# A change to a kernel

A Trainium2 kernel in raw Bass. Each change is traced through the code before it is run; then its result is given, and at the end why.

## The inputs

From the reference program:

~~~python
kernel_name = 'mk_xattn_ffn_d4_seqx_r8_a664a6'
~~~

The reference program's inputs, by name, type and shape:

~~~text
x: float32 [8, 128, 128]
ctx_1024: float32 [8, 128, 128]
mask_Bx1xSxS2_bk0: bool [8, 1, 128, 128]
L0_xattn_Wq: float32 [128, 128]
L0_xattn_Wk: float32 [128, 128]
L0_xattn_Wv: float32 [128, 128]
L0_xattn_Wo: float32 [128, 128]
L0_ffn_Ws: float32 [128, 8]
L0_ffn_bs: float32 [8]
L0_ffn_W1: float32 [8, 128, 512]
L0_ffn_b1: float32 [8, 512]
L0_ffn_W2: float32 [8, 512, 128]
L0_ffn_b2: float32 [8, 128]
L1_xattn_W_q: float32 [128, 128]
L1_xattn_W_k: float32 [128, 128]
L1_xattn_W_v: float32 [128, 128]
L1_xattn_W_proj: float32 [128, 128]
L1_xattn_b_proj: float32 [128]
L1_ffn_w_gate: float32 [384, 128]
L1_ffn_w_up: float32 [384, 128]
L1_ffn_w_down: float32 [128, 384]
L2_xattn_Wq: float32 [128, 128]
L2_xattn_bq: float32 [128]
L2_xattn_Wkv: float32 [128, 256]
L2_xattn_bkv: float32 [256]
L2_xattn_Wo: float32 [128, 128]
L2_xattn_bo: float32 [128]
L2_ffn_centroids: float32 [8, 128]
L2_ffn_ln_g: float32 [8, 128]
L2_ffn_ln_b: float32 [8, 128]
L2_ffn_W1: float32 [8, 128, 512]
L2_ffn_b1: float32 [8, 512]
L2_ffn_W2: float32 [8, 512, 128]
L2_ffn_b2: float32 [8, 128]
L3_xattn_Wq: float32 [16, 128, 8]
L3_xattn_bq: float32 [16, 8]
L3_xattn_Wk: float32 [16, 128, 8]
L3_xattn_bk: float32 [16, 8]
L3_xattn_Wv: float32 [16, 128, 8]
L3_xattn_bv: float32 [16, 8]
L3_xattn_Wo: float32 [128, 128]
L3_xattn_bo: float32 [128]
L3_ffn_routers: float32 [4, 128, 16]
L3_ffn_W1: float32 [16, 128, 512]
L3_ffn_W2: float32 [16, 512, 128]
~~~

## The kernel

This version passes the check below. Parts that the changes do not touch are left out, as marked.

~~~python
import concourse.bass as bass
from concourse import mybir
from contextlib import ExitStack
F32 = mybir.dt.float32
BF16 = mybir.dt.bfloat16
I32 = mybir.dt.int32
U32 = mybir.dt.uint32
U8 = mybir.dt.uint8
ALU = mybir.AluOpType
ACT = mybir.ActivationFunctionType
AX = mybir.AxisListType
P = 128
B = 8
# ... lines 14 to 16 left out
HC = 8
HV = 4
# ... lines 19 to 23 left out
QC = QF // P
# ... lines 25 to 33 left out
ORDER = [g for n in range(GS) for g in (n, GS + 2 * n, GS + 2 * n + 1)]
ORDER8 = ORDER[0:3 * (E8 * SB // P)] + list(range(GS + 2 * (E8 * SB // P), NG))
CAP = 128
RW = P + 4
PAD_ID = B * P
OLD = [B, NG, NG, NG]
# ... lines 40 to 45 stand in the diff
MAGIC = 1.5 * 2.0 ** 23
QMAX = 32767.0
WMAX = 7.0
# ... lines 49 to 64 left out
        self.before, self.par = before, par
# ... lines 66 to 74 left out
def build(nc, a, out):
    ctx = ExitStack()
    with ctx:
        def sb(name, shape, dt=F32):
            return ctx.enter_context(nc.sbuf_tensor(name, shape, dt))
        sems = {}
        def S(name):
            if name not in sems:
                sems[name] = ctx.enter_context(nc.semaphore(name))
            return sems[name]
# ... lines 85 to 97 left out
        scr = sb("scr", [P, 3 * QC * B * P])
        PT = [scr[:, 0:2048].rearrange("p (c n) -> p c n", c=2), scr[:, 6144:8192].rearrange("p (c n) -> p c n", c=2)]
        QT = scr[:, 2048:4096].rearrange("p (c b q) -> p c b q", c=2, b=B)
        Km = scr[:, 4096:6144].rearrange("p (u c v k) -> p u c v k", u=KB, c=2, v=2)
# ... lines 102 to 107 stand in the diff
        prest = scr[:, 8896:8896 + B * E8].rearrange("p (e b) -> p e b", e=E8)
        ties = scr[:, 8960:8960 + 3 * B * E8].rearrange("p (n b e) -> p n b e", n=3, b=B)
        brow = scr[0:2 * 8, 4096:4096 + P].rearrange("p (h r) -> p h r", h=HC)
# ... lines 111 to 119 stand in the diff
        wv = sb("wv", [P, 4, D])
        wo = sb("wo", [P, 4, D])
        bcol = sb("bcol", [P, 8, 2])
# ... lines 123 to 125 left out
        identb = sb("identb", [P, P], BF16)
# ... lines 127 to 129 left out
        hmask = sb("hmask", [P, HC])
        hmask4 = sb("hmask4", [P, HV])
        hmask2 = sb("hmask2", [P, 2])
        ind = sb("ind", [P, 2, 2, HC * P], BF16)
# ... lines 134 to 136 left out
        mv = sb("mv", [P, B, 2])
        rstd = sb("rstd", [P, B])
# ... lines 139 to 146 left out
        nbd = scr[:, 8320:8320 + GD * (FC + 1) * NS].rearrange("p (q c u) -> p q c u", q=GD, c=FC + 1)
# ... lines 148 to 165 left out
        iot = scr[:, 8448:8448 + P].bitcast(I32)
# ... lines 167 to 174 left out
        jcmp = scr[0:1, 7040:7040 + NB * E16].rearrange("p (j e) -> p j e", j=NB)
# ... lines 176 to 186 left out
        hb = sb("hb", [P, F])
        oU = hb
        hs = sb("hs", [P, F])
# ... lines 190 to 195 stand in the diff
        enough = sb("enough", [P, 1], BF16)
        idx = sb("idx", [P, E8], I32)
        idxf = sb("idxf", [P, E8])
        rv = sb("rv", [P, E8])
        xn2 = scr[:, 2048:3072].rearrange("p (b d) -> p b d", b=B)
        toki = scr[:, 0:B * P].bitcast(I32)
        tokf = scr[:, 1024:1024 + B * P]
        oh = scr[:, 2048:4096].rearrange("p (a t) -> p a t", a=2)
        ohT = scr[0:E8, 1024:1024 + B * P]
# ... lines 205 to 208 left out
        W1d = [KTf[:, 0:2 * F], KTf[:, 2 * F:4 * F], scr[:, 7296:7296 + 2 * F],
               b2r[:, :, :].rearrange("p e d -> p (e d)")]
        W2d = [b1r[:, 2 * n:2 * n + 2, :].rearrange("p u f -> p (u f)") for n in range(4)]
        xsg = scr[:, 0:1024].rearrange("p (a d) -> p a d", a=XG)
        ysg = scr[:, 1024:1024 + NG * D].rearrange("p (a d) -> p a d", a=NG)
        yt = scr[:, 3072:4096].rearrange("p (b d) -> p b d", b=B)
        lane1 = scr[:, 4096:4608].bitcast(BF16).rearrange("p (b s) -> p b s", b=B)
        hsg = scr[:, 4608:5632].rearrange("p (a f) -> p a f", a=2)
        hTg = scr[:, 5632:6656].rearrange("p (a f) -> p a f", a=2)
        group1 = scr[:, 6656:6656 + B * NG // 2].bitcast(BF16).rearrange("p (b g) -> p b g", b=B)
        tokg = scr[:, 6720:6720 + B * NG].bitcast(BF16).rearrange("p (b n g) -> p b n g", b=B, n=2)
        rows = scr[:, 0:NG * RW].rearrange("p (g c) -> p g c", g=NG)
        lanen = scr[:, 1600:2368].bitcast(BF16).rearrange("p (b s) -> p b s", b=NG)
        groupn = scr[:, 2368:2440].bitcast(BF16).rearrange("p (b g) -> p b g", b=NG)
        fromg = scr[:, 2440:2584].bitcast(BF16).rearrange("p (b n g) -> p b n g", b=NG, n=2)
        wg = scr[:, 2584:2800].bitcast(BF16).rearrange("p (b g n) -> p b g n", b=NG, n=3)
# ... lines 225 to 246 left out
        QG, QU, QV = (scr[:, QC * B * P * n:QC * B * P * (n + 1)].rearrange("p (c t) -> p c t", c=QC) for n in range(3))
# ... lines 248 to 250 left out
        psum = ctx.enter_context(nc.psum_tensor("psum", [P, 8, 512], F32))
        bank = [psum[:, n, :] for n in range(8)]
# ... lines 253 to 259 left out
        WU = 4
        def pair(u):
            return psum[:, u:u + 2, :].rearrange("p a n -> p (a n)")
        PAD = [("wq", 0, 0), ("wk", 0, 1), ("wq", 2, 2), ("wk", 2, 3), ("wq", 3, 4), ("wk", 3, 5)]
# ... lines 264 to 273 stand in the diff
            for i in tiles:
                for c in range(2):
                    pool.wait_ge(S("k_copied"), 4 * L + 2 * (i // 4) + c + 1)
# ... lines 277 to 281 left out
        def act_xnT(act, m):
            for n in range(2):
                act.wait_ge(S("xnT_ps"), 2 * m + n + 1)
                act.activation(xnT[:, 512 * n:512 * n + 512], bank[n], ACT.Copy).then_inc(S("xnT_copied"), 1)
        def act_attention(act, L):
            n0 = B * L
            def copies(dst, src_sem, done, row, which):
                for n in which:
                    h, c = n // 2, n % 2
                    act.wait_ge(S(src_sem), 4 * L + n + 1)
                    act.activation(dst[:, c, 4 * h:4 * h + 4, :].rearrange("p b k -> p (b k)"), bank[4 + n],
                                   ACT.Identity, bias=bcol[:, row, c:c + 1]).then_inc(S(done), 1)
            def exp(i, c):
# ... lines 295 to 297 left out
                act.activation(PT[i % 2][:, c, :], pair(WU), ACT.Exp, scale=SCALE
                               ).then_inc(S(f"exp{c}"), 1)
            def copy_oU(i):
# ... lines 301 to 303 left out
                act.activation(oU[:, :], bank[6], ACT.Copy).then_inc(S("oU_copied"), 1)
            def copy_oT(i):
                act.wait_ge(S("oT_ps"), n0 + i + 1)
                act.activation(oT[:, :], outs(i)[:, 0:P], ACT.Copy).then_inc(S("oT_copied"), 1)
            copies(KT, "k_ps", "k_copied", 4 + L, range(4))
            for n in range(2):
                act.wait_ge(S("xnT_ps"), 2 * XT[L] + n + 1)
                act.activation(xnT[:, 512 * n:512 * n + 512], bank[6 * n], ACT.Copy).then_inc(S("xnT_copied"), 1)
                copies(QT, "q_ps", "q_copied", L, range(2 * n, 2 * n + 2))
            for i in range(B + 2):
                if 1 < i < B:
                    copy_oT(i - 2)
                if i < B:
                    exp(i, 0)
# ... lines 318 to 321 left out
                if i < B:
                    exp(i, 1)
        def tile_stats(dve, tiles, src):
            for b in tiles:
                last = dve.bn_stats(stats[:, b, :], src[:, b, :])
            return last
        def part_variance(dve, link, n, i, last):
            link(dve, last)
            for b in PARTS[n][i]:
                last = dve.bn_aggr(mv[:, b, :], stats[:, b, :])
            last.then_inc(S("var_ready"), 1)
        def normalise_tiles(dve, n, i, src, dst, tiles):
            dve.wait_ge(S("rstd_ready"), part(n, i))
            for b in tiles:
                dve.tensor_scalar(dst[:, b, :], src[:, b, :], mv[:, b, 0:1], rstd[:, b:b + 1],
                                  ALU.subtract, ALU.mult).then_inc(S("xn_ready"), 1)
        def sum_and_normalise(dve, link, n, add):
            for i, tiles in enumerate(HALVES):
                add(i)
                part_variance(dve, link, n, i, tile_stats(dve, tiles, x))
            for i, tiles in enumerate(HALVES):
                normalise_tiles(dve, n, i, x, xn, tiles)
        def dve_values(dve, L):
            if L > 0:
                dve.wait_ge(S("ld_bo"), 16 * 5)
            for n in range(2):
# ... lines 348 to 350 left out
                if L in VB:
                    for b in range(4):
                        last = dve.tensor_tensor(dst[:, b], src[:, b],
                                                 bv[:, VB[L], :].rearrange("p (h d) -> p h d", h=H), ALU.add)
                else:
                    last = dve.tensor_copy(dst, src)
            last.then_inc(S("v_copied"), 1)
        def dve_attention(dve, link, L):
# ... lines 359 to 372 left out
            def zeros(i, c):
                dve.wait_ge(S(f"scores{c}"), n0 + i + 1)
                dve.tensor_scalar(ind[:, i % 2, c, :], pair(2 * c), 0.0, FILL, ALU.is_equal, ALU.mult
                                  ).then_inc(S(f"zeros{c}"), 1)
            def maxima(i, c):
                dve.wait_ge(S(f"masked{c}" if L == 0 else f"scores{c}"), n0 + i + 1)
                dve.tensor_reduce(Mp[:, HC * c:HC * c + HC, DH:DH + 1],
                                  pair(2 * c).rearrange("p (j k) -> p j k", j=HC), AX.X, ALU.max, negate=True
                                  ).then_inc(S(f"max{c}"), 1)
            def residual(i):
                dve.wait_ge(S("proj_ps"), n0 + i + 1)
                xi = x[:, i, :]
                ins = dve.tensor_tensor(xi, xi, outs(i)[:, P:2 * P], ALU.add)
                if L in OB:
# ... lines 387 to 402 stand in the diff
            maxima(0, 0)
            maxima(0, 1)
            shifted_queries(0)
            if L == 0:
                zeros(1, 0)
# ... lines 408 to 418 stand in the diff
                    else:
                        maxima(i + 1, 1)
                if i >= B:
                    dve.wait_ge(S("x_res"), n0 + i - 2)
                    last = tile_stats(dve, [i - 3], x)
                if i == B:
                    part_variance(dve, link, n, 0, last)
                    normalise(B - 1)
                if i == B + 1:
# ... lines 428 to 435 stand in the diff
                    shifted_queries(i + 1)
                if 2 < i < B:
                    dve.wait_ge(S("x_res"), n0 + i - 2)
                    last = tile_stats(dve, [i - 3], x)
                if i + 2 < B and L == 0:
# ... lines 441 to 448 stand in the diff
            part_variance(dve, link, n, 1, tile_stats(dve, [B - 1], x))
            normalise_tiles(dve, n, 1, x, xn, PARTS[n][1])
        def unread(pe, b, n):
            for _ in range(n):
                pe.matmul(bank[b], identb[:, :], spareb, start=True, stop=True)
        def unread_beside(pe, n):
            for _ in range(n):
                pe.matmul(bank[6][:, 256:512], identb[:, :], spareb[:, 0:256], start=False, stop=True, skip_group_check=True)
# ... lines 457 to 463 left out
                    ins.then_inc(S("xnT_ps"), 1)
        def pe_attention(pe, L):
# ... lines 466 to 472 stand in the diff
                pe.wait_ge(S("b2_folded"), 1)
            if L == 3:
                pe.wait_ge(S("y_ready"), M0.nb + M1.nb)
                pe.wait_ge(S("hT_copied"), M0.nb + M1.nb)
            def project(w, src, n):
                h, c = n // 2, n % 2
                return pe.matmul(bank[4 + n], w[:, L, HC * c:HC * c + HC, :].rearrange("p h r -> p (h r)"),
                                 src[:, 512 * h:512 * h + 512], start=True, stop=True)
            def phase(p, n):
                i, c = p // 2, p % 2
                j, d = (p - 3) // 2, (p - 3) % 2
                scoring, weighing = i < B, 0 <= j < B
                if n == 0:
# ... lines 486 to 489 left out
                    if weighing and d == 0:
# ... lines 491 to 493 left out
                    if weighing and d == 1:
# ... lines 495 to 497 left out
                if scoring:
                    for s in (n, n + 2):
                        rows = slice(32 * s, 32 * s + 32)
                        ins = pe.matmul(bank[2 * c + s // 2][:, 2 * P * n:2 * P * n + 2 * P], QT[rows, c, i, :],
                                        Km[rows, i % KB, c, :, :].rearrange("p v k -> p (v k)"),
                                        start=n == 0, stop=L > 1, skip_group_check=True)
                    if n == 1 and L != 1:
                        ins.then_inc(S(f"scores{c}"), 1)
                if weighing:
                    for v in range(2):
                        for s in (1 - n, 3 - n):
# ... lines 509 to 516 stand in the diff
                    return
                if scoring and L == 1:
                    for r in range(2):
                        ins = pe.matmul(bank[2 * c + r].rearrange("p (j k) -> p j k", j=4), identb[:, :],
# ... lines 521 to 531 stand in the diff
                pe.wait_ge(S(f"zeros{c}"), i + 1)
                for r in range(2):
                    ins = pe.matmul(bank[2 * c + r], identb[:, :], ind[:, i % 2, c, 512 * r:512 * r + 512],
                                    start=False, stop=True, skip_group_check=True)
                ins.then_inc(S(f"masked{c}"), 1)
            def turn_maxima(i):
                for c in range(2):
                    pe.wait_ge(S(f"max{c}"), n0 + i + 1)
                if i > 2:
                    pe.wait_ge(S("x_res"), n0 + i - 2)
                for c in range(2):
# ... lines 543 to 552 stand in the diff
                    h = HC * c + j
                    p, g = 32 * (h % 4), h // 4
                    ins = pe.matmul(bank[6][p:p + DH + 1, P * g:P * g + P], Va[:, i, h, :],
                                    PT[i % 2][:, c, P * j:P * j + P], start=True, stop=True)
# ... lines 557 to 640 left out
                    unread(pe, 7, 2)
                if i > 0:
                    turn_outputs(i - 1)
# ... lines 644 to 650 stand in the diff
            unread(pe, 0, 4)
            out_transpose(B - 1)
            unread(pe, 0, 2)
            out_project(B - 1)
            unread(pe, 0, 3)
        def steps(nb, first, last, step):
            for j in range(first, last):
                step(j, j % 2, lambda d, j=j: 0 <= j + d < nb)
        def expert(eng, m, j):
            return j
        def pe_blocks(pe, m, pick):
# ... lines 662 to 680 left out
            def combine(j, p):
                pe.wait_ge(S("y_ready"), n0 + j + 1)
                for b in range(B):
                    ins = pe.matmul(bank[6 + b // 4][:, P * (b % 4):P * (b % 4) + P], oh[:, p, P * b:P * b + P],
                                    ys[:, p, :], start=False, stop=True, skip_group_check=True)
# ... lines 686 to 695 left out
            def step(j, p, ok):
# ... lines 697 to 709 left out
        def act_blocks(act, m):
# ... lines 711 to 716 left out
            def step(j, p, ok):
# ... lines 718 to 720 left out
        def dve_blocks(dve, link, m, hots, chosen):
# ... lines 722 to 732 left out
            def hidden(j):
                e = expert(dve, m, j)
                dve.wait_ge(S("h_ps"), n0 + j + 1)
                bias = b1r[:, bass.ds(e, 1), :].rearrange("p a f -> p (a f)")
                if due(n0 + j):
                    dve.wait_ge(S("h_ready"), n0 + j)
                dve.tensor_tensor(hb[:, :], bank[1], bias, ALU.add).then_inc(S("hb_ready"), 1)
            def outputs(j, p):
                e = expert(dve, m, j)
                bias = b2r[:, e, :]
# ... lines 743 to 748 left out
                dve.tensor_tensor(ys[:, p, :], bank[3][:, 0:D], bias, ALU.add).then_inc(S("y_ready"), 1)
            def step(j, p, ok):
# ... lines 751 to 762 left out
            steps(m.nb, -1, m.nb + 1, step)
# ... lines 764 to 784 left out
        def dve_softmax(dve, link, k, E, bias=None):
            v = lambda t: t[:, 0:B * E].rearrange("p (b e) -> p b e", b=B)
            dve.wait_ge(S("logits"), k.logits + 1)
            if bias is None:
                link(dve, dve.tensor_copy(lg[:, 0:B * E], bank[4][:, 0:B * E]))
            else:
                link(dve, dve.tensor_tensor(v(lg), v(bank[4]), bias.unsqueeze(1).to_broadcast([P, B, E]), ALU.add))
            link(dve, dve.tensor_reduce(r1[:, 0:B].unsqueeze(2), v(lg), AX.X, ALU.max))
            dve.tensor_tensor(v(lg), v(lg), r1[:, 0:B].unsqueeze(2).to_broadcast([P, B, E]), ALU.subtract
                              ).then_inc(S("logits_shifted"), 1)
            dve.wait_ge(S("logits_exp"), k.exps + 1)
            link(dve, dve.tensor_reduce(r1[:, 0:B].unsqueeze(2), v(lt), AX.X, ALU.add))
# ... lines 797 to 802 left out
        def pe_choice(pe):
            pe_xnT(pe, 1, "xn_ready", B)
            unread(pe, 5, 3)
            pe_logits(pe, M0, rw[:, 0, :], E8)
            pe_later_weights(pe)
            pe.wait_ge(S("probs"), 1)
# ... lines 809 to 820 stand in the diff
                pe.matmul(bank[4][:, 64 + r:65 + r], same[:, :], enough[:, :], start=True, stop=True
                          ).then_inc(S("digit_ps"), 1)
# ... lines 823 to 829 stand in the diff
            def pick(e):
                pe.wait_ge(S("pick_step"), e + 3)
                if e > 1:
# ... lines 833 to 842 left out
            pe_blocks(pe, M0, pick)
        def dve_choice(dve, link):
            dve_softmax(dve, link, M0, E8, bs8[:, :]).then_inc(S("probs"), 1)
# ... lines 846 to 873 stand in the diff
            limits = bank[4][:, P:2 * P].rearrange("p (e k) -> p e k", e=E8)[:, :, 0].unsqueeze(1).to_broadcast([P, B, E8])
            dve.tensor_tensor(over[:, :, 0, :], prob1, limits, ALU.is_gt)
            dve.tensor_tensor(over[:, :, 1, :], prob1, limits, ALU.is_equal).then_inc(S("pick_step"), 1)
            dve.wait_ge(S("pick_ps"), 2)
            ahead = bank[5][:, 0:P].rearrange("p (b g e) -> p b g e", b=B, g=2)
            link(dve, dve.tensor_scalar(c1[:, 0:E8], bank[5][:, 256:256 + E8], -1.0, float(CAP), ALU.mult, ALU.add))
# ... lines 880 to 886 left out
            def hots(e):
                for b in range(B):
                    ins = dve.tensor_scalar(hot[:, e, b, :], lanes[:, :], ties[:, 2, b, e:e + 1], None, ALU.is_equal)
                ins.then_inc(S("pick_step"), 1)
            def chosen(e):
                c = bank[5 - e % 2][:, 320 + 5 * e:325 + 5 * e]
                dve.wait_ge(S("pick_ps"), e + 3)
                dve.tensor_reduce(idxf[:, e:e + 1], c[:, 0:2], AX.X, ALU.add)
                dve.tensor_reduce(rv[:, e:e + 1], c[:, 2:5], AX.X, ALU.add)
# ... lines 896 to 907 left out
            sum_and_normalise(dve, link, XL[1], add)
        def pool_choice(pool, link):
            def gather(j):
                p = j % 2
                if due(j - 1):
# ... lines 913 to 920 stand in the diff
                             ).then_inc(S("tokens_numbered"), 1)
            pool.tensor_scalar(tv[:, :, :, 0], blank[:, 0, 0:B].unsqueeze(1).to_broadcast([P, E8, B]), float(B * P), None,
                               ALU.subtract)
# ... lines 924 to 927 left out
            link(pool, pool.tensor_tensor(prest, p, tv[:, :, :, 2], ALU.subtract))
            link(pool, pool.tensor_copy(tv[:, :, :, 3], prest))
            link(pool, pool.tensor_tensor(prest, prest, tv[:, :, :, 3], ALU.subtract))
# ... lines 931 to 935 left out
        def dve_quantised_weights(dve, link):
# ... lines 937 to 940 left out
            link(dve, dve.tensor_reduce(wsc[:, :].unsqueeze(2), v, AX.X, ALU.max, apply_absolute_value=True))
# ... lines 942 to 945 left out
            link(dve, dve.tensor_scalar(flat, flat, MAGIC, MAGIC, ALU.add, ALU.subtract))
            dve.tensor_tensor(v, v, wide(wsc), ALU.mult).then_inc(S("wq4"), 1)
        def pe_later_weights(pe):
# ... lines 949 to 951 left out
            ins.then_inc(S("late_ps"), 1)
# ... lines 953 to 955 left out
            ins.then_inc(S("late_ps"), 1)
            pe.wait_ge(S("wq4"), 1)
            pe.wait_ge(S("xnT_copied"), 4)
            for n in range(3):
                for t in range(QC):
                    ins = pe.transpose(bank[[0, 1, 5][n]][:, P * t:P * t + P], wqr[:, n, P * t:P * t + P], ident[:, :])
                ins.then_inc(S("late_ps"), 1)
        def act_later_weights(act):
            act.wait_ge(S("late_ps"), 1)
            for n, dst in enumerate((wq[:, 1, :, 0:DH], wk[:, 1, :, 0:DH])):
                act.activation(dst, bank[2][:, P * n:P * n + P].rearrange("p (h d) -> p h d", h=H), ACT.Copy)
            act.activation(wv[:, 1, :], bank[2][:, 2 * P:3 * P], ACT.Copy)
            act.activation(wo[:, 1, :], bank[2][:, 3 * P:4 * P], ACT.Copy).then_inc(S("late_copied"), 1)
            act.wait_ge(S("late_ps"), 2)
            act.activation(lnT[:, :, :].rearrange("p n e -> p (n e)"), bank[3][:, 0:2 * E8], ACT.Copy)
            act.activation(nb1[:, FC, :], bank[3][:, 0:E8], ACT.Copy)
            act.activation(rw[:, 1, :], bank[3][:, 2 * E8:3 * E8], ACT.Copy).then_inc(S("late_copied"), 1)
# ... lines 973 to 981 stand in the diff
            if unit is not None:
                link(dve, dve.tensor_scalar(am[:, 4:5], unit, 1.0 / QMAX, None, ALU.mult))
            dst = scale_of(k)
            dve.wait_ge(S("max_all_ps"), k + 1)
            link(dve, dve.tensor_reduce(am[:, 5:6], bank[7][:, 0:P], AX.X, ALU.max))
# ... lines 987 to 999 left out
        def dve_quantised(dve, link):
# ... lines 1001 to 1003 left out
            dve.tensor_reduce(am[:, 6:7], xn[:, :, :].rearrange("p b d -> p (b d)"), AX.X, ALU.max,
# ... lines 1005 to 1009 left out
            dve.tensor_scalar(h0, h0, MAGIC, None, ALU.subtract).then_inc(S("xnT_copied"), 1)
            dve.wait_ge(S("act_scaled"), 1)
            dve.tensor_scalar(h1, h1, MAGIC, None, ALU.subtract).then_inc(S("xnT_copied"), 1)
            def row_max_products(which):
                for n in range(6):
                    dve.wait_ge(S("gu_ps"), 6 * which + n + 1)
                    c, k, h = GU[n] if which == 0 else GU[n // 2 + 3 * (n % 2)]
                    last = dve.tensor_reduce(rs[:, n:n + 1], bank[k], AX.X, ALU.max, apply_absolute_value=True)
                link(dve, last)
                dve.tensor_reduce(am[:, 6:7], rs[:, 0:6], AX.X, ALU.max).then_inc(S("row_max"), 1)
            row_max_products(0)
            qg = dve_scale(dve, link, 1, qx[:, 0:1])
            for c in range(2):
                dve.tensor_scalar(QG[:, c, :].rearrange("p (h n) -> p h n", h=2), psum[:, PAIRS[c], :], qg[:, 1:2], MAGIC,
# ... lines 1024 to 1026 left out
            for c in range(QC):
# ... lines 1028 to 1030 left out
                link(dve, dve.scalar_tensor_tensor(v, v, MAGIC, QG[:, c, :], ALU.subtract, ALU.mult))
                last = dve.tensor_reduce(rs[:, c:c + 1], v, AX.X, ALU.max, apply_absolute_value=True)
            link(dve, last)
            dve.tensor_reduce(am[:, 6:7], rs[:, 0:QC], AX.X, ALU.max).then_inc(S("row_max"), 1)
            link(dve, dve.tensor_scalar(rs[:, 8:9], qg[:, 0:1], 2.0 ** -16, None, ALU.mult))
            qv = dve_scale(dve, link, 3, rs[:, 8:9])
            for c in range(QC):
# ... lines 1038 to 1045 left out
                last = dve.tensor_reduce(rs[:, c:c + 1], v, AX.X, ALU.max, apply_absolute_value=True)
            link(dve, last)
            dve.tensor_reduce(am[:, 6:7], rs[:, 0:QC], AX.X, ALU.max).then_inc(S("row_max"), 1)
            link(dve, dve.tensor_tensor(rs[:, 9:10], qv[:, 0:1], qu[:, 0:1], ALU.mult))
            qw = dve_scale(dve, link, 4, rs[:, 9:10])
            for c in range(2):
                v = QV[:, c, :]
                link(dve, dve.tensor_scalar(v, v, qw[:, 1:2], MAGIC, ALU.mult, ALU.add))
                dve.tensor_scalar(v, v, MAGIC, None, ALU.subtract).then_inc(S("o_whole"), 1)
# ... lines 1055 to 1060 left out
        def act_quantised(act):
# ... lines 1062 to 1069 left out
            act.activation(QG[:, 2, :].rearrange("p (h n) -> p h n", h=2), psum[:, PAIRS[2], :], ACT.Identity,
                           scale=qg[:, 1:2], bias=magic).then_inc(S("gate2_taken"), 1)
            act.wait_ge(S("gate_taken"), 1)
            act.activation(QG[:, 0, :], QG[:, 0, :], ACT.Identity, bias=unmagic).then_inc(S("act_step"), 1)
            for c in range(QC):
# ... lines 1075 to 1078 left out
                act.activation(QV[:, c, :], QG[:, c, :], ACT.Sigmoid, scale=qg[:, 0:1]).then_inc(S("act_step"), 1)
# ... lines 1080 to 1083 left out
            for c in range(QC):
                act.activation(QU[:, c, :].rearrange("p (h n) -> p h n", h=2), psum[:, PAIRS[c], :], ACT.Identity,
                               scale=scale_of(2)[:, 1:2], bias=magic).then_inc(S("up_taken"), 1)
            b1p = bank[6][:, 0:FC * E8].rearrange("p (c e) -> p c e", c=FC)
            act.wait_ge(S("b1_folded_ps"), 1)
            act.activation(b1rows, bank[6][0:E8, :], ACT.Copy).then_inc(S("b1_copied"), 1)
# ... lines 1090 to 1092 left out
            act.activation(b1z[:, :, :, E8 - 1], b1p, ACT.Copy).then_inc(S("b1_copied"), 1)
# ... lines 1094 to 1100 left out
            act.activation(QV[:, 2, :], QV[:, 2, :], ACT.Identity, bias=unmagic).then_inc(S("act_scaled"), 1)
            act.wait_ge(S("b2_folded_ps"), 1)
            act.activation(b2p[:, :], bank[6][0:E8, P:P + D], ACT.Copy).then_inc(S("b2_folded"), 1)
        def pool_quantised(pool):
# ... lines 1105 to 1108 left out
            for c in range(1, QC):
                pool.wait_ge(S("gate_taken" if c == 1 else "gate2_taken"), 2 if c == 1 else 1)
                pool.tensor_scalar(QG[:, c, :], QG[:, c, :], MAGIC, None, ALU.subtract).then_inc(S("gate_whole"), 1)
            for c in range(QC):
                pool.wait_ge(S("up_taken"), c + 1)
                pool.tensor_scalar(QU[:, c, :], QU[:, c, :], MAGIC, None, ALU.subtract).then_inc(S("up_whole"), 1)
        def pe_quantised(pe):
# ... lines 1116 to 1150 left out
            pe.wait_ge(S("late_copied"), 5)
# ... lines 1152 to 1175 left out
            for c in range(QC):
# ... lines 1177 to 1180 left out
                for b in range(B):
                    ins = pe.matmul(bank[b // 4][:, P * (b % 4):P * (b % 4) + P], QV[:, c, P * b:P * b + P],
                                    wqT[:, 2, P * c:P * c + P], start=c == 0 and b % 4 == 0, stop=c == QC - 1,
                                    skip_group_check=True)
# ... lines 1185 to 1224 left out
        def sp_rows(sp, li):
            for g in range(NG):
                sp.wait_ge(S("y_ready"), chain_group(li, g) + 1)
                sp.dma_start(rows_to[li][P * g:P * g + P, :], rows[:, g, :]).then_inc(S("rows_stored"), 16)
# ... lines 1229 to 1250 left out
        def act_routed(act):
            act_xnT(act, M1.xt)
            for n in range(2):
                act.wait_ge(S("ohT_ps"), n + 1)
                act.activation(ohT[:, 512 * n:512 * n + 512], bank[6 + n][0:E8, :], ACT.Copy).then_inc(S("ohT_copied"), 1)
            for n, dst in enumerate((hs, hT)):
                act.wait_ge(S("bias_ps"), n + 1)
                act.activation(dst[:, :], bank[6 + n], ACT.Copy).then_inc(S("bias_copied"), 1)
            act.wait_ge(S("ld_e2"), 16 * (1 + FC))
            def hidden(g):
# ... lines 1261 to 1264 left out
                act.activation(hsg[:, g % 2, :], bank[1 + g % 2], ACT.Copy).then_inc(S("h_ready"), 1)
            def outputs(g):
                act.wait_ge(S("y_ps"), chain_group(-1, g) + 1)
                act.activation(ysg[:, g, :], bank[[5, 7][g % 2]][:, 0:D], ACT.Copy).then_inc(S("y_ready"), 1)
            act_steps(act, -1, hidden, outputs)
        def act_layer(act, li):
# ... lines 1271 to 1285 left out
            def outputs(g):
# ... lines 1287 to 1289 left out
                act.activation(rows[:, g, 0:D], bank[[5, 7][g % 2]][:, 0:D], ACT.Copy,
                               scale=wslot[:, ORDER[g]:ORDER[g] + 1]).then_inc(S("y_ready"), 1)
            act_steps(act, li, hidden, outputs)
        def pool_routed(pool):
# ... lines 1294 to 1317 left out
            for n, bias in enumerate((hs, hT)):
                pool.wait_ge(S("bias_copied"), n + 1)
                xv = flat(x[:, 4 * n:4 * n + 4, :])
                pool.tensor_tensor(xv, xv, bias[:, :], ALU.add).then_inc(S("x_plus"), 1)
# ... lines 1322 to 1492 left out
        def dve_layer(dve, link, li):
# ... lines 1494 to 1513 left out
            if li == 0:
                last = dve_choose(dve, link, li, 0, range(B))
            else:
# ... lines 1517 to 1519 left out
                last = dve_choose(dve, link, li, 1, range(FIRST, NG))
            last.then_inc(S("onehot"), 1)
# ... lines 1522 to 1535 left out
            with nc.allow_low_precision(reason="the sum of two whole numbers, written as a row's number"):
                dve.tensor_reduce(rowi[:, :].unsqueeze(2), bank[4][:, 256:256 + 2 * NG].rearrange("p (n g) -> p g n", n=2),
                                  AX.X, ALU.add).then_inc(S("rowi_ready"), 1)
# ... lines 1539 to 1657 left out
        def pe_layer(pe, li):
# ... lines 1659 to 1661 left out
            def turn_rows(g):
                n = chain_group(li, g)
                pe.wait_ge(S("y_ready"), n + 1)
                pe.transpose(bank[[5, 7][g % 2]][:, P:2 * P], rows[:, g, 0:D], ident[:, :]).then_inc(S("yT_ps"), 1)
# ... lines 1666 to 1747 left out
        def _(sp):
# ... lines 1749 to 1763 left out
            sp.dma_start(mask8[:, :, :], a["mask_Bx1xSxS2_bk0"].rearrange("b a q k -> q (a b) k")
                         ).then_inc(S("ld_mask"), 16)
# ... lines 1766 to 1806 left out
            sp.wait_ge(S("late_ps"), 5)
# ... lines 1808 to 1828 left out
        def _(pool):
# ... lines 1830 to 1850 left out
            pool_rstd(pool, link, XL[0], 0)
            link(pool, pool.affine_select(out=hmask[:, :], in_=hmask[:, :], compare_op=ALU.is_ge, fill=0.0, base=0,
                                          pattern=[[-ROWS, HC]], channel_multiplier=1))
            link(pool, pool.affine_select(out=hmask[:, :], in_=hmask[:, :], compare_op=ALU.is_ge, fill=0.0,
                                          base=ROWS - 1, pattern=[[ROWS, HC]], channel_multiplier=-1))
            link(pool, pool.tensor_tensor(hmask4[:, :], hmask[:, 0:HV], hmask[:, HV:HC], ALU.add))
            pool.tensor_tensor(hmask2[:, :], hmask4[:, 0:2], hmask4[:, 2:4], ALU.add)
            pool.wait_ge(S("ident_ready"), 1)
            pool.tensor_copy(identb[:, :], ident[:, :]).then_inc(S("consts"), 1)
# ... lines 1860 to 1864 left out
            link(pool, pool.affine_select(out=tri[:, :], in_=tri[:, :], compare_op=ALU.is_gt, fill=0.0, base=0,
# ... lines 1866 to 1877 left out
            for n, spare_rows in enumerate((B * P, NG * P)):
# ... lines 1879 to 1886 left out
            for L in range(4):
                first = 1 if L == 3 else 0
                pool_attention(pool, L, range(first))
                if L > 0:
                    for i in range(2):
# ... lines 1892 to 1901 stand in the diff
                    pool.wait_ge(S("ld_w"), 16 * (len(PAD) - 2))
                    pad(PAD[2:])
                    pool_choice(pool, link)
# ... lines 1905 to 1914 left out
        def _(act):
            act.dma_start(x[:, :, :], a["x"].rearrange("b p d -> p b d")).then_inc(S("ld_x"), 16)
            for n, k in enumerate(["L0_xattn_Wq", "L0_xattn_Wk"]):
                act.dma_start(wraw[:, n, :], a[k]).then_inc(S("ld_w0"), 16)
            for n in range(2):
                act.wait_ge(S("ctx_ps"), n + 1)
                act.activation(ctxT[:, 512 * n:512 * n + 512], bank[n], ACT.Copy).then_inc(S("ctx_copied"), 1)
            act.wait_ge(S("bcol_ps"), 1)
            act.activation(bcol[:, :, :].rearrange("p n c -> p (n c)"), bank[2][:, 0:16], ACT.Copy
                           ).then_inc(S("bcol_copied"), 1)
            for L in range(4):
                act_attention(act, L)
                if L == 0:
# ... lines 1928 to 1934 stand in the diff
                if L == 2:
                    act_routed(act)
# ... lines 1937 to 1990 left out
XL = [0, 2, 4, 7]
# ... lines 1992 to 2013 left out
~~~

## The check

Each version is built for the chip and then run in the instruction-level simulator with its race detector on. The run must end, and the outputs must be finite and agree with the reference within bounds. A version can fail by a data race, a semaphore race, a deadlock, NaN or inf, wrong values, a read of memory that it has not written, or a refusal by the build. The simulator fills memory that was never written with NaN and refuses most reads of bytes that still belong to an earlier tile.

## Change 1, to the kernel above

~~~diff
--- before.py
+++ after.py
@@ -40,6 +40,7 @@
 FIRST = NG - 3
 NT = 4
 BITS = [26, 22, 18, 14, 10, 6, 2, 0]
+WHOLE = 5
 FILL = -(2.0 ** 100)
 SCALE = float(DH) ** -0.5
 EPS = 1e-5
@@ -102,6 +103,7 @@
         hot = scr[:, 4096:8192].bitcast(BF16).rearrange("p (e b s) -> p e b s", e=E8, b=B)
         probs = scr[:, 4096:5120].rearrange("p (b e k) -> p b e k", b=B, e=E8)
         prob1 = probs[:, :, :, 0]
+        probsT = scr[:, 2048:2048 + B * P]
         same = scr[:, 9152:9216].bitcast(BF16)
         above = scr[:, 8192:8704].bitcast(BF16)
         tv = scr[:, 8704:8704 + E8 * B * 5 // 2].bitcast(BF16).rearrange("p (e b n) -> p e b n", e=E8, b=B)
@@ -111,9 +113,6 @@
         craw = scr[:, 0:B * D].rearrange("p (b d) -> p b d", b=B)
         fill = sb("fill", [P, B, P], BF16)
         spareb = fill[:, 0:4, :].rearrange("p b k -> p (b k)")
-        unmasked = sb("unmasked", [P, B], BF16)
-        eps1 = sb("eps1", [P, B])
-        keepT = sb("keepT", [P, B, P], BF16)
         mask8 = sb("mask8", [P, B, P], U8)
         wq = sb("wq", [P, 4, H, ROWS])
         wk = sb("wk", [P, 4, H, ROWS])
@@ -190,6 +189,8 @@
         hT = sb("hT", [P, F])
         ys = sb("ys", [P, 2, D])
         kv = sb("kv", [P, len(BITS)], I32)
+        kvm = sb("kvm", [P, WHOLE])
+        lowf = sb("lowf", [P, 2])
         tbits = sb("tbits", [P, 4], I32)
         low, base, delta, cand = (tbits[:, n:n + 1] for n in range(4))
         cnt = sb("cnt", [P, 1])
@@ -264,10 +265,7 @@
         def pool_rstd(pool, link, n, i):
             t = slice(PARTS[n][i].start, PARTS[n][i].stop)
             pool.wait_ge(S("var_ready"), part(n, i))
-            if n == XL[1]:
-                link(pool, pool.tensor_tensor(rstd[:, t], mv[:, t, 1], eps1[:, t], ALU.add))
-            else:
-                link(pool, pool.tensor_scalar(rstd[:, t], mv[:, t, 1], EPS, None, ALU.add))
+            link(pool, pool.tensor_scalar(rstd[:, t], mv[:, t, 1], EPS, None, ALU.add))
             pool.tensor_tensor(rstd[:, t], rstd[:, t], half[:, t], ALU.pow).then_inc(S("rstd_ready"), 1)
         def pool_attention(pool, L, tiles):
             n0 = B * L
@@ -387,16 +385,9 @@
                     link(dve, ins)
                     ins = dve.tensor_tensor(xi, xi, bo[:, OB[L], :], ALU.add)
                 ins.then_inc(S("x_res"), 1)
-            def mask_exp(i, c):
-                dve.wait_ge(S(f"exp{c}"), n0 + i + 1)
-                e = PT[i % 2][:, c, :].rearrange("p (h q) -> p h q", h=HC)
-                dve.scalar_tensor_tensor(e, e, 2.0, keepT[:, i, :].unsqueeze(1).to_broadcast([P, HC, P]), ALU.min, ALU.mult
-                                         ).then_inc(S("masked_exp"), 1)
             n = XL[L] + 1
             if L < 3:
                 dve_values(dve, L)
-            if L == 1:
-                dve.wait_ge(S("late_copied"), 6)
             if L == 0:
                 zeros(0, 0)
                 zeros(0, 1)
@@ -408,11 +399,9 @@
             maxima(1, 0)
             for i in range(B + 2):
                 if L == 0 and i == B - 1:
-                    dve.wait_ge(S("fill_ready"), 1)
-                    with nc.allow_low_precision(reason="a maximum of two values that 16 bits hold"):
-                        link(dve, dve.tensor_reduce(unmasked[:, :].unsqueeze(2), fill[:, :, :], AX.X, ALU.max))
-                    dve.tensor_tensor(fill[:, :, :], fill[:, :, :], unmasked[:, :].unsqueeze(2).to_broadcast([P, B, P]),
-                                      ALU.subtract).then_inc(S("fill_ready"), 1)
+                    dve.wait_ge(S("ld_mask"), 16)
+                    dve.tensor_scalar(fill[:, :, :], mask8[:, :, :], 1.0, -FILL, ALU.subtract, ALU.mult
+                                      ).then_inc(S("fill_ready"), 1)
                 if i + 1 < B:
                     if L == 0:
                         zeros(i + 1, 1)
@@ -428,8 +417,6 @@
                     normalise_tiles(dve, n, 0, x, xn, range(0, 6))
                 if i > 1:
                     residual(i - 2)
-                if i < B and L == 1:
-                    mask_exp(i, 0)
                 if i + 1 < B:
                     if L == 0:
                         maxima(i + 1, 1)
@@ -441,8 +428,6 @@
                     zeros(i + 2, 0)
                 if 0 < i < B:
                     normalise(i - 1)
-                if i < B and L == 1:
-                    mask_exp(i, 1)
                 if i + 2 < B:
                     maxima(i + 2, 0)
             dve.wait_ge(S("x_res"), n0 + B)
@@ -466,7 +451,7 @@
             n0 = B * L
             if L == 1:
                 pe.wait_ge(S("ld_wv"), 64)
-                pe.wait_ge(S("fill_ready"), 2)
+                pe.wait_ge(S("fill_ready"), 1)
                 pe.wait_ge(S("w_pad"), len(PAD))
                 pe.wait_ge(S("late_copied"), 1)
             if L == 2:
@@ -509,8 +494,8 @@
                             rows = slice(32 * s, 32 * s + 32)
                             k = P * (2 * (1 - n) + v)
                             ins = pe.matmul(bank[WU + s // 2][:, k:k + P], Km[rows, j % KB, d, v, :], Qa[rows, d, :],
-                                            start=n == 0 and v == 0, stop=L > 0, skip_group_check=True)
-                    if n == 1 and L > 0:
+                                            start=n == 0 and v == 0, stop=L > 1, skip_group_check=True)
+                    if n == 1 and L > 1:
                         ins.then_inc(S(f"weights_ps{d}"), 1)
                 if n == 0:
                     ins.then_inc(S("half_phase"), 1)
@@ -521,11 +506,16 @@
                                         fill[:, i, :].unsqueeze(1).to_broadcast([P, 4, P]),
                                         start=False, stop=True, skip_group_check=True)
                     ins.then_inc(S(f"scores{c}"), 1)
-                if weighing and L == 0:
+                if weighing and L < 2:
                     for r in range(2):
-                        for v in range(HV):
-                            k = P * (HV * r + v)
-                            ins = pe.matmul(bank[WU + r][:, P * v:P * v + P], ind[:, j % 2, d, k:k + P], identb[:, :],
+                        if L == 0:
+                            for v in range(HV):
+                                k = P * (HV * r + v)
+                                ins = pe.matmul(bank[WU + r][:, P * v:P * v + P], ind[:, j % 2, d, k:k + P], identb[:, :],
+                                                start=False, stop=True, skip_group_check=True)
+                        else:
+                            ins = pe.matmul(bank[WU + r].rearrange("p (j k) -> p j k", j=4), fill[:, j, :],
+                                            identb[:, :].unsqueeze(1).to_broadcast([P, 4, P]),
                                             start=False, stop=True, skip_group_check=True)
                     ins.then_inc(S(f"weights_ps{d}"), 1)
             def mask_zeros(i, c):
@@ -543,10 +533,7 @@
                     ins = pe.transpose(bank[7][:, P * c:P * c + P], Mpf[:, P * c:P * c + P], ident[:, :])
                 ins.then_inc(S("max_ps"), 1)
             def attend(i, c):
-                if L == 1:
-                    pe.wait_ge(S("masked_exp"), 2 * i + c + 1)
-                else:
-                    pe.wait_ge(S(f"exp{c}"), n0 + i + 1)
+                pe.wait_ge(S(f"exp{c}"), n0 + i + 1)
                 if c == 0 and i > 0:
                     pe.wait_ge(S("oU_copied"), n0 + i)
                 for j in range(HC):
@@ -644,7 +631,7 @@
             attend(B - 1, 1)
             out_transpose(B - 2)
             if L == 0:
-                pe.wait_ge(S("fill_ready"), 2)
+                pe.wait_ge(S("fill_ready"), 1)
             unread(pe, 0, 2)
             turn_outputs(B - 1)
             out_project(B - 2)
@@ -809,12 +796,8 @@
             for b in range(B):
                 ins = pe.transpose(bank[6 + b // 4][:, P * (b % 4):P * (b % 4) + P],
                                    probs[:, b, :, :].rearrange("p e k -> p (e k)"), ident[:, :])
-            ins.then_inc(S("probsT"), 1)
-            pe.wait_ge(S("fill_ready"), 2)
-            pe.wait_ge(S("late_copied"), 2)
-            for b in range(B):
-                ins = pe.matmul(bank[2 + b // 4][:, P * (b % 4):P * (b % 4) + P], fill[:, b, :], identb[:, :], start=True, stop=True)
-            ins.then_inc(S("late_ps"), 1)
+                if b % 4 == 3:
+                    ins.then_inc(S("probsT"), 1)
             pe.wait_ge(S("tokens_numbered"), 2)
             for r in range(len(BITS)):
                 pe.wait_ge(S("enough"), r + 1)
@@ -823,7 +806,7 @@
             pe.wait_ge(S("pick_step"), 1)
             pe.transpose(bank[4][:, P:2 * P], low.bitcast(F32).to_broadcast([P, P]), ident[:, :]
                          ).then_inc(S("pick_ps"), 1)
-            pe.wait_ge(S("late_copied"), 6)
+            pe.wait_ge(S("late_copied"), 5)
             pe.wait_ge(S("pick_step"), 2)
             pe_prefix(pe, E16).then_inc(S("pick_ps"), 1)
             pe.wait_ge(S("tokens_numbered"), 3)
@@ -846,28 +829,44 @@
             for r, bit in enumerate(BITS):
                 dve.tensor_scalar(kv[:, r:r + 1], iotp[:, :], ROWS - 1 if r + 1 < len(BITS) else 3, bit,
                                   ALU.bitwise_and, ALU.logical_shift_left)
-            link(dve, dve.memset(low, 0))
-            rows = psum[:, 6:8, :].rearrange("p a n -> p (a n)")
-            dve.wait_ge(S("probsT"), 1)
-            for r, bit in enumerate(BITS):
-                step = 2.0 ** bit
-                last = r + 1 == len(BITS)
-                limit = kv[:, 0:1] if r == 0 else cand
-                link(dve, dve.tensor_scalar(above, rows, limit.bitcast(F32), None, ALU.is_ge, ALU.add,
+            link(dve, dve.memset(lowf[:, 0:1], 0.0))
+            for r in range(WHOLE):
+                last = dve.tensor_scalar(kvm[:, r:r + 1], kv[:, r + 1:r + 2], -2.0 ** BITS[r], None, ALU.add)
+            link(dve, last)
+            digit = lambda r: bank[4][:, 64 + r:65 + r]
+            dve.wait_ge(S("late_copied"), 7)
+            def test(r, limit):
+                link(dve, dve.tensor_scalar(above, probsT, limit.bitcast(F32), None, ALU.is_ge, ALU.add,
                                             accum_out=cnt[:, :]))
-                dve.tensor_scalar(enough[:, :], cnt[:, :], CAP - 0.5, 0.25 if last else step, ALU.is_ge, ALU.mult
-                                  ).then_inc(S("enough"), 1)
-                if not last:
+                dve.tensor_scalar(enough[:, :], cnt[:, :], CAP - 0.5, 0.25 if r + 1 == len(BITS) else 2.0 ** BITS[r],
+                                  ALU.is_ge, ALU.mult).then_inc(S("enough"), 1)
+            limit = kv[:, 0:1]
+            for r in range(WHOLE):
+                test(r, limit)
+                if r > 0:
+                    link(dve, dve.scalar_tensor_tensor(lowf[:, 0:1], digit(r - 1), -2.0 ** BITS[r - 1], lowf[:, 0:1], ALU.add, ALU.add))
+                link(dve, dve.tensor_tensor(lowf[:, 1:2], lowf[:, 0:1], kvm[:, r:r + 1], ALU.add))
+                dve.wait_ge(S("digit_ps"), r + 1)
+                link(dve, dve.tensor_tensor(cand, digit(r), lowf[:, 1:2], ALU.add))
+                limit = cand
+            r = WHOLE
+            test(r, cand)
+            link(dve, dve.scalar_tensor_tensor(lowf[:, 0:1], digit(r - 1), -2.0 ** BITS[r - 1], lowf[:, 0:1], ALU.add, ALU.add))
+            link(dve, dve.tensor_scalar(lowf[:, 1:2], lowf[:, 0:1], -2.0 ** BITS[r], None, ALU.add))
+            dve.wait_ge(S("digit_ps"), r + 1)
+            link(dve, dve.tensor_tensor(low, digit(r), lowf[:, 1:2], ALU.add))
+            link(dve, dve.tensor_tensor(cand, low, kv[:, r + 1:r + 2], ALU.bitwise_or))
+            for r in range(WHOLE + 1, len(BITS)):
+                test(r, cand)
+                if r + 1 < len(BITS):
                     link(dve, dve.tensor_tensor(base, low, kv[:, r + 1:r + 2], ALU.bitwise_or))
                 dve.wait_ge(S("digit_ps"), r + 1)
-                link(dve, dve.tensor_scalar(delta, bank[4][:, 64 + r:65 + r], -step, None, ALU.add))
-                if not last:
+                link(dve, dve.tensor_scalar(delta, digit(r), -2.0 ** BITS[r], None, ALU.add))
+                if r + 1 < len(BITS):
                     link(dve, dve.tensor_tensor(cand, base, delta, ALU.bitwise_or))
-                ins = dve.tensor_tensor(low, low, delta, ALU.bitwise_or)
-                if last:
-                    ins.then_inc(S("pick_step"), 1)
+                    link(dve, dve.tensor_tensor(low, low, delta, ALU.bitwise_or))
                 else:
-                    link(dve, ins)
+                    dve.tensor_tensor(low, low, delta, ALU.bitwise_or).then_inc(S("pick_step"), 1)
             dve.memset(psum[:, 6:8, :], 0.0).then_inc(S("sums_clear"), 1)
             over = ohb[:, 0:B * E16].rearrange("p (b g e) -> p b g e", b=B, g=2)
             dve.wait_ge(S("pick_ps"), 1)
@@ -913,8 +912,6 @@
                     pool.wait_ge(S("xsT_ps"), j - 1)
                 pool.indirect_dma_start(xs[:, p, :], None, xn_d[:, :], bass.IndirectOffsetOnAxis(idx[:, j:j + 1], 0)
                                         ).then_inc(S(f"gathered{p}"), 16)
-            pool.wait_ge(S("fill_ready"), 2)
-            link(pool, pool.tensor_scalar(eps1[:, :], unmasked[:, :], -2.0 ** 20, EPS, ALU.mult, ALU.add))
             link(pool, pool.iota(toki, [[1, B * P]], 0, 0))
             pool.tensor_copy(tokf, toki).then_inc(S("tokens_numbered"), 1)
             pool.tensor_copy(same.rearrange("p (e k) -> p e k", e=HC), hmask[:, :].unsqueeze(2).to_broadcast([P, HC, ROWS])
@@ -973,9 +970,10 @@
             for n in range(3):
                 act.wait_ge(S("late_ps"), n + 3)
                 act.activation(wqT[:, n, :], bank[[0, 1, 5][n]][:, 0:QF], ACT.Copy).then_inc(S("late_copied"), 1)
-        def act_keep(act):
-            act.wait_ge(S("late_ps"), 6)
-            act.activation(keepT[:, :, :], psum[:, 2:4, :].rearrange("p a (b q) -> p (a b) q", b=4), ACT.Copy, scale=-1.0 / FILL, bias=1.0).then_inc(S("late_copied"), 1)
+        def act_probs(act):
+            for n in range(2):
+                act.wait_ge(S("probsT"), n + 1)
+                act.activation(probsT[:, 512 * n:512 * n + 512], bank[6 + n], ACT.Copy).then_inc(S("late_copied"), 1)
         def scale_of(k):
             return qs[:, k, :] if k < 3 else qo[:, k - 3, :]
         def dve_scale(dve, link, k, unit=None):
@@ -1892,10 +1890,6 @@
                         pool_rstd(pool, link, XL[L], i)
                     pool.wait_ge(S("xn_ready"), XR[L] + B)
                 pool_attention(pool, L, range(first, B))
-                if L == 0:
-                    pool.wait_ge(S("ld_mask"), 16)
-                    pool.tensor_scalar(fill[:, :, :], mask8[:, :, :], 1.0, -FILL, ALU.subtract, ALU.mult
-                                       ).then_inc(S("fill_ready"), 1)
                 for i in range(2):
                     pool_rstd(pool, link, XL[L] + 1, i)
                 if L == 0:
@@ -1928,7 +1922,7 @@
                     act_xnT(act, 1)
                     act_softmax(act, M0, E8)
                     act_later_weights(act)
-                    act_keep(act)
+                    act_probs(act)
                     act_blocks(act, M0)
                 if L == 1:
                     act_quantised(act)
~~~

### Trace

1. Hunks in order.
 - Constants: `WHOLE = 5`; `probsT = scr[:, 2048:3072]`; `unmasked`, `eps1`, `keepT` go; `kvm` [P,5] and `lowf` [P,2] appear.
 - `pool_rstd`: one EPS form for every layer.
 - DVE attention: `mask_exp` and the `late_copied` 6 wait go; DVE now writes `fill` from `mask8`.
 - PE attention: `fill_ready` 1 instead of 2; for L == 1 the mask is accumulated into banks 4 and 5; `attend` waits on `exp{c}`.
 - `pe_choice`: `probsT` is incremented per bank, the fill transposes go, `late_copied` 6 becomes 5.
 - `dve_choice`: the threshold search is rewritten over `probsT`, `lowf`, `kvm` and bank 4 columns 64 to 71.
 - Pool: the `eps1` and `fill` writes go. ACT: `act_keep` becomes `act_probs`.

2. Space. `keepT` gives back 8 × 128 × 2 = 2048 bytes per partition, while `kvm` and `lowf` take 28. There is no growth.

3. `fill`. DVE at L == 0, i == 7 waits `ld_mask` 16 and computes (m − 1) × 2^100, so 0 or −2^100, both exact in bf16. Does a PE `unread` of `spareb` race with it? DVE wrote `fill` at this same place before, but then also behind Pool's increment. DVE still has `maxima(7, 1)` of the previous trip in front, whose wait is `masked1` at 8, produced by PE after the scoring of tile 7. The Pool path needed only Km tile 7; Km holds 2048 / 512 = 4 slots, so that edge is earlier in PE's stream. The later `unread(pe, 0, 2)` is behind `pe.wait_ge(S("fill_ready"), 1)`. The `unread` calls in left-out lines cannot be traced. One increment is left, and every printed wait asks for 1.

4. L == 1 masking. The scores get `fill` with q on partitions. The weights use lhsT `fill[:, j, :]` and rhs `identb` broadcast over four heads: out[k, q] = fill[q, k], the layout of the weights, four blocks of 128 filling one bank. `if n == 1 and L > 1` moves the `weights_ps{d}` increment to the mask matmul, one per tile and half as before. Is a fully masked row wrong now that `eps1` is gone? Its scores all become −2^100, the negated maximum is +2^100, the weights become 2^100 − 2^100 = 0, and exp gives a uniform row. A partly masked row gets about −2^100 at masked keys, hence 0. The values are sound, and the old `min(e, 2) * keepT` repair is not needed.

5. Removed waits of that part. `masked_exp` had DVE between ACT and PE on PT. With no DVE writer, `pe.wait_ge(S(f"exp{c}"), n0 + i + 1)` orders ACT's write before `attend`. `keepT` has no reader left, so the DVE wait on `late_copied` 6 may go too.

6. `act_probs` counts. `late_ps` is 1, 2, then 3 to 5 and ends at 5; SP's printed wait for 5 is met. `late_copied` is 2 + 3 = 5 from `act_later_weights`, then 6 and 7, all on ACT, and DVE waits 7. PE's wait at 5 covers the copy out of bank 5. PE issues `pe_later_weights` before its `probs` wait, and the old DVE wait on `probsT` depended on the same chain, so no cycle appears.

7. Bytes of `probsT`. They are QT's first half, finished once attention 0 is over; `oh` and `xn2` alias them. The writer of `oh` is left out, but `hots` is later on DVE than the last `test`, which is linked. Banks 6 and 7: ACT reads each after its own `probsT` increment, and DVE's `memset(psum[:, 6:8, :])` is behind `late_copied` 7. `probsT` is written in full (two times 512) before that wait passes.

8. Arithmetic of the search. `kvm[r]` = kv[r+1] − 2^BITS[r]. Trip r = 0: digit is (d+1)·2^26; `lowf[1]` = kv[1] − 2^26; cand = d·2^26 + kv[1]. Middle trip r = 2: `lowf[0]` first gains digit(1) − 2^22, then cand = low + d·2^18 + kv[3]. Last whole trip r = 4: cand is a multiple of 2^6 below 2^30, so 24 bits, which fp32 holds exactly. At r = 5, `low` is also a multiple of 2^6. From r = 6 the code goes back to integer ORs with bits 2 and 0. Old and new thresholds agree.

9. Operands. `scalar_tensor_tensor` has one PSUM input and one SBUF input; `tensor_tensor(cand, digit(r), lowf…)` likewise. That keeps to the limit of one PSUM tensor input on VectorE. `kv` and `kvm` are linked before use.

10. Bank 4 during the search. PE does, per r, `pe.wait_ge(S("enough"), r + 1)` and then a matmul to `bank[4][:, 64 + r:65 + r]`. DVE does `test(r, limit)`, whose last instruction increments `enough` to r + 1, then for r > 0 `scalar_tensor_tensor(lowf[:, 0:1], digit(r - 1), …)`, and only after that `dve.wait_ge(S("digit_ps"), r + 1)`. For r = 1: `enough` reaches 2, PE is free to write column 65, and DVE reads column 64. Does anything order the two? PE's matmul waits only for `enough` 2, given before the read; DVE's read needs only `digit_ps` 1. Nothing orders them.

11. Do different columns save it? The Trainium skill's PSUM page says that TensorE writing and VectorE reading one bank and quadrant at once is a collision even at disjoint columns, and that guarding must go by bank. Both accesses span all 128 partitions. The old code read only after its `digit_ps` wait and linked each read before the next `enough`. The kernel elsewhere alternates `bank[5 - e % 2]` for small results in distinct columns. The same open pair recurs at r = 2, 3, 4 and at r = 5 with digit(4). Steps 6 and 7 of the search read after their wait and are clean.

12. Weighing. Masking, counts and values close; steps 10 and 11 leave five unordered PE-write and DVE-read pairs on bank 4, first met at r = 1. The remaining doubt is whether the detector judges such a pair by bank or by bytes. The forecast is a data race by PSUM bank conflict.

Verdict before the run: it fails with a data race (chance of passing: 35 in 100).

### Result

The version failed with a data race.

~~~text
PsumBankConflict: PSUM bank conflict (core 0): PE WRITE(psum) and the earlier DVE READ(psum) both use PSUM bank 4, partitions 0-31, and nothing orders them: the earlier instruction is DVE instruction #149 and engine PE is only synchronized with DVE instructions through #148.
Prior Instruction I-3877 : DVE TensorScalarPtr out=[dt.float32@lowf_set:[[2, 128], [1, 1]]] in=[dt.float32@psum_set+2112:[[4096, 128], [1, 1]], -67108864, dt.float32@lowf_set:[[2, 128], [1, 1]]] op0=AluOpType.add reverse0=False op1=AluOpType.add reverse1=False apply_transpose=False is_tensor_scalar_addr=False is_scalar_tensor_tensor=True is_tensor_tensor_scan=False negate_second_output=False  update:S[dve_step]++1
Current Instruction I-8324 :  PE Matmult wait:S[enough]>=2 out=[dt.float32@psum_set+2113:[[4096, 128], [1, 1]]] in=[dt.bfloat16@enough_set:[[1, 128], [1, 1]], dt.bfloat16@scr_set+18304:[[18432, 128], [1, 128]]] start_tensor_calc=True stop_tensor_calc=True tile_size=(128, 128) tile_position=(0, 0)  update:S[digit_ps]++1
~~~

## Trying a fix

Steps 10 and 11 found this. DVE #149 is the read of `digit(0)`, psum column 2112, in trip r = 1. PE's write to column 2113 waits for `enough` 2, which reaches only DVE #148. The straight-line read of `digit(4)` needs the same move.

~~~diff
--- before.py
+++ after.py
@@ -843,7 +843,7 @@
             limit = kv[:, 0:1]
             for r in range(WHOLE):
-                test(r, limit)
                 if r > 0:
                     link(dve, dve.scalar_tensor_tensor(lowf[:, 0:1], digit(r - 1), -2.0 ** BITS[r - 1], lowf[:, 0:1], ALU.add, ALU.add))
+                test(r, limit)
                 link(dve, dve.tensor_tensor(lowf[:, 1:2], lowf[:, 0:1], kvm[:, r:r + 1], ALU.add))
                 dve.wait_ge(S("digit_ps"), r + 1)
@@ -851,6 +851,6 @@
                 limit = cand
             r = WHOLE
+            link(dve, dve.scalar_tensor_tensor(lowf[:, 0:1], digit(r - 1), -2.0 ** BITS[r - 1], lowf[:, 0:1], ALU.add, ALU.add))
             test(r, cand)
-            link(dve, dve.scalar_tensor_tensor(lowf[:, 0:1], digit(r - 1), -2.0 ** BITS[r - 1], lowf[:, 0:1], ALU.add, ALU.add))
             link(dve, dve.tensor_scalar(lowf[:, 1:2], lowf[:, 0:1], -2.0 ** BITS[r], None, ALU.add))
             dve.wait_ge(S("digit_ps"), r + 1)
~~~

Every read of `digit(r - 1)` now follows its `digit_ps` wait and is linked before `test(r, ...)` raises `enough`, so PE's next write to bank 4 is ordered behind it. The sums and all counts stay the same, and no space is added. The remaining risk is a second fault that this one hid, in the reuse of `probsT` bytes or in left-out lines around `fill`; that risk looks moderate. Chance of passing: 83 in 100.

The patched version passed the check.

The pass confirms the reordering in the simulator; the patched version was not run on a chip. It cures the fault, since each late read is now linked before the `enough` that frees PE's next write. It gives up one overlap: that addition no longer runs beside PE's matmul, while the `lowf[:, 1:2]` sum still does. Alternating `digit` over banks 4 and 5 might keep that overlap. Neither hunk was tested alone.

## Why change 1 failed

The deciding rule comes from the Trainium skill's PSUM page: two engines must not touch one bank and quadrant at once, disjoint columns included. DVE's own `digit_ps` wait for r + 1 stands after the late read and so cannot guard it.

Before the change, the digit's column was read into `delta` and that read was linked in the same trip, ahead of the next `enough`.

A chip would be harmed where the two overlap: that page reports `PSUM_COLLISION` and mostly wrong data for the reader (not run here).

The trace in hindsight. The forecast was right, and steps 10 and 11 decided it. Their recount of five open pairs holds against the code; the message names the first, and the failing run stopped there. Step 12's doubt, bank or bytes, is settled: the checker judges by bank and 32-partition group. Step 3's account of what "the Pool path needed" rests on left-out lines of `pool_attention`. The patched version passed, so no second fault was hidden behind the five pairs under this check.

To carry over. When a PSUM read is moved behind the semaphore increment that frees the other engine's next write, check that something else orders the two or that the write goes to another bank or partition quadrant; a different column of the same bank does not separate TensorE from VectorE.
